# A change to a kernel

A Trainium2 kernel in raw Bass. Each change is traced through the code before it is run; then its result is given, and at the end why.

## The inputs

From the reference program:

~~~python
kernel_name = 'mk_seq_postln_d1_jaxref_r4_af8b33'
~~~

The reference program's inputs, by name, type and shape:

~~~text
L0_attn_x: float32 [8, 1024, 256]
L0_attn_Wq1: float32 [256, 256]
L0_attn_Wq2: float32 [256, 256]
L0_attn_Wk1: float32 [256, 256]
L0_attn_Wk2: float32 [256, 256]
L0_attn_Wv: float32 [512, 256]
L0_attn_Wc: float32 [256, 512]
L0_attn_gn_w: float32 [32]
L0_attn_gn_b: float32 [32]
L0_attn_gamma: float32 [32]
L0_attn_lq1: float32 [16, 1, 1]
L0_attn_lk1: float32 [16, 1, 1]
L0_attn_lq2: float32 [16, 1, 1]
L0_attn_lk2: float32 [16, 1, 1]
L0_ffn_wqkv: float32 [2, 256, 1536]
L0_ffn_q_scale: float32 [2, 64]
L0_ffn_k_scale: float32 [2, 64]
L0_ffn_wo: float32 [2, 512, 256]
L0_ffn_ln_g: float32 [2, 256]
L0_ffn_ln_b: float32 [2, 256]
L0_ffn_w1: float32 [2, 256, 1364]
L0_ffn_b1: float32 [2, 1364]
L0_ffn_w2: float32 [2, 682, 256]
L0_ffn_b2: float32 [2, 256]
~~~

## The kernel

This version passes the check below. Parts that the changes do not touch are left out, as marked.

~~~python
import math
from contextlib import ExitStack
import concourse.bass as bass
from concourse import mybir
F32 = mybir.dt.float32
F32R = mybir.dt.float32r
BF16 = mybir.dt.bfloat16
ALU = mybir.AluOpType
ACT = mybir.ActivationFunctionType
AX_X = mybir.AxisListType.X
P = 128
EPS = 1e-5
# ... lines 13 to 16 left out
VC = 2 * HS
# ... lines 18 to 24 left out
LAYERS = 2
LHEADS = 8
LD = 64
WIN = 8
HID = 682
HB = 6
HLAST = HID - (HB - 1) * P
HPAIR = 64 + HLAST
NORM_SHIFT = 10
def done(n):
    return n + START
def sent(n):
    return 16 * n + START
# ... lines 38 to 78 left out
def fbank(m, use):
    return 2 if (m + use) % 2 else 7
V_USE = (0, 5, 12, 18)
def score_cols(hp, n):
    return slice(hp % 2 * 256, hp % 2 * 256 + n)
# ... lines 84 to 88 left out
def program(nc, d, nb):
    assert nb % 2 == 0
    with ExitStack() as ctx:
        top = [nc.sbuf_base]
        places = {}
        def sb(name, shape, dt):
            n = 2 if dt == BF16 else 4
            for x in shape[1:]:
                n *= x
            at = (top[0] + 31) // 32 * 32
            top[0] = at + n
            places[name] = at
            return nc.alloc_sbuf_tensor_at(name, shape, dt, offset=at)
        def low_of(tile, name, shape):
            return nc.alloc_sbuf_tensor_at(name, shape, F32R, offset=places[tile])
        def over(tile, name, shape):
            return nc.alloc_sbuf_tensor_at(name, shape, F32, offset=places[tile])
        def sem(name):
            s = ctx.enter_context(nc.semaphore(name))
            counters.append(s)
            return s
        counters = []
        ps = ctx.enter_context(nc.psum_tensor("ps", [P, 8, 512], F32))
# ... lines 112 to 163 left out
        wql = low_of("wqkv0", "wql", [P, 2, 1536])
# ... lines 165 to 183 left out
        vt = sb("vt", [P, 2, 512], F32)
        ptw = sb("ptw", [P, 4, 4, P], F32)
        oth = sb("oth", [P, 4, 512], F32R)
        otl = sb("otl", [P, 4, 512], F32R)
        cn = sb("cn", [P, 2, 512], F32)
        sqf = sb("sqf", [P, 2, 512], F32)
        cnl = low_of("cn", "cnl", [P, 2, 512])
        cnh = low_of("sqf", "cnh", [P, 2, 512])
        both = sb("both", [P, 2, 512], F32)
        assert top[0] <= base_late, top[0]
        top[0] = base_late
        wo = sb("wo", [P, 4, 256], F32)
        wol = low_of("wo", "wol", [P, 4, 256])
        woh = sb("woh", [P, 4, 256], F32R)
        xh = sb("xh", [P, 2, 2, P], F32R)
        xl = sb("xl", [P, 2, 2, P], F32R)
        w1 = sb("w1", [P, 2, 2 * HB - 1, P], F32)
# ... lines 201 to 213 stand in the diff
        sqx = sb("sqx", [P, 2, 512], F32)
        wqkv = [wqkv0, over("xf", "wqkv1", [P, 2, 1536])]
        assert places["sqx"] + 4096 == places["xf"] + 12288
        rlx = sb("rlx", [P, 512], F32)
        assert top[0] <= nc.sbuf_top, top[0]
        const_ready = sem("const_ready")
        w_ready = sem("w_ready")
        x_ready = [sem(f"x_ready{i}") for i in range(4)]
        ident_ready = sem("ident_ready")
        lam_ready = sem("lam_ready")
        proj_full = sem("proj_full")
        high_done = sem("high_done")
        rest_done = sem("rest_done")
        mid_done = sem("mid_done")
        low_done = sem("low_done")
        v_done = sem("v_done")
        op_ready = [sem(f"op_ready{u}") for u in range(UNROLL)]
# ... lines 231 to 270 left out
        w2_ready = sem("w2_ready")
# ... lines 272 to 307 left out
        xsum_done = sem("xsum_done")
        ssum_done = sem("ssum_done")
        fm_full = sem("fm_full")
        fc_done = sem("fc_done")
        fs_done = sem("fs_done")
        fv_full = sem("fv_full")
        fl_done = sem("fl_done")
        fr_done = sem("fr_done")
        fn_done = sem("fn_done")
        ch_done = sem("ch_done")
        cl_done = sem("cl_done")
        bw_full = sem("bw_full")
        b1_done = sem("b1_done")
        w1h_done = sem("w1h_done")
        w1l_done = sem("w1l_done")
        g_full = sem("g_full")
        gv_done = sem("gv_done")
        a_full = sem("a_full")
# ... lines 326 to 331 stand in the diff
        xf_sum = sem("xf_sum")
        xfc_sum = sem("xfc_sum")
        lm_full = sem("lm_full")
        lc_done = sem("lc_done")
        lq_done = sem("lq_done")
        lqc_sum = sem("lqc_sum")
        lvar_full = sem("lvar_full")
        ll_done = sem("ll_done")
        lr_done = sem("lr_done")
        last_done = sem("last_done")
        storedf = sem("storedf")
        TENSORS_A = 6
        ALL = nb * HEADS
        SLOTS_ALL = AHEAD + (ALL - 2) * SLOTS + 1
        ITER = nb * LAYERS
        LAST = ITER * WIN
        FIRST = 2 * nb * (LAYERS - 1)
# ... lines 349 to 351 left out
        def _(sp):
# ... lines 353 to 358 left out
            def load_x(b):
                for half in range(2):
                    if b >= 2:
                        sp.wait_ge(z_done, done((b - 2) * 4 + 2 * half + 2))
                    cols = slice(half * 512, half * 512 + 512)
                    sp.dma_start(xt[:, b % 2, :, cols], d["x"][b, :, :, cols].rearrange("c p t -> p c t")).then_inc(x_ready[b % 2 * 2 + half], 16)
            def store_x(b):
                for half in range(2):
                    cols = slice(half * 512, half * 512 + 512)
                    sp.wait_ge(norm_done, done(b * 2 + half + 1))
                    sp.dma_start(d["sx"][b, :, :, cols].rearrange("c p t -> p c t"), z[:, :, cols]).then_inc(stored[half], 16)
# ... lines 370 to 385 left out
            def values_out(g):
# ... lines 387 to 392 left out
                rows = slice(VC * (h % 4), VC * (h % 4 + 1))
                sp.dma_start(ya[rows, h // 4, :], wy[64:96, h % 2, :]).then_inc(y_ready[h % 2], 16)
                sp.dma_start(yb[rows, :], wy[96:128, h % 2, :]).then_inc(y_ready[h % 2], 16)
# ... lines 396 to 399 left out
            def load(lb, half):
# ... lines 401 to 403 left out
                if lb >= nb:
                    sp.wait_ge(storedb[half], sent(lb - nb + 1))
                sp.dma_start(xs[:, :, 1 + half * 512:513 + half * 512],
                             d["sx"][lb, :, :, half * 512:half * 512 + 512].rearrange("c p t -> p c t")).then_inc(xs_ready[half], 16)
            def load_second_phase():
                for u in range(UNROLL):
                    sp.wait_ge(op_ready[u], sent(12 * ALL // UNROLL))
                for half in range(2):
                    sp.wait_ge(stored[half], sent(1))
# ... lines 413 to 440 left out
            for half in range(2):
                sp.wait_ge(stored[half], sent(nb))
            def load_first(m):
                n = m - FIRST
                b, half = divmod(n, 2)
                if n:
                    sp.wait_ge(storedf, sent(n))
# ... lines 448 to 472 left out
            fill(b1, "b1", 0, b1_ready)
            fill(w2, "w2", 0, w2_ready)
# ... lines 475 to 479 left out
            for lb in range(ITER):
# ... lines 481 to 484 left out
                if lb == nb:
# ... lines 486 to 489 left out
                    sp.wait_ge(hh_done, done(lb * 2 * HB))
                    fill(w1, "w1", 1, w1_ready)
                    fill(b1, "b1", 1, b1_ready)
                if lb:
                    hand_over(2 * lb - 1)
                if lb == nb:
                    fill(w2, "w2", 1, w2_ready)
# ... lines 497 to 504 left out
            sp.wait_ge(storedf, sent(HALVES - FIRST))
        @block.tensor
        def _(pe):
            pe.wait_ge(w_ready, sent(TENSORS_A))
# ... lines 509 to 525 left out
            def project_qk(b, k, bank, kcs):
                c, n, half = k // 8, k % 8 // 2, k % 2
                if kcs[0] == 0:
                    pe.wait_ge(x_ready[b % 2 * 2 + half], sent(b // 2 + 1))
# ... lines 530 to 534 left out
            def project_v(b, n, bank, blocks):
                j, t = n // 2, n % 2
                if blocks[0] == 0:
                    pe.wait_ge(x_ready[b % 2 * 2 + t], sent(b // 2 + 1))
# ... lines 539 to 544 left out
            def project_out(b, n, bank, fs):
                oc, half = n % 2, n // 2
                for f in fs:
                    pe.wait_ge(yn_done, done(b * 4 + f + 1))
                    mmi = in_columns(bank, 0, 512, wc[:, f, oc * P:(oc + 1) * P],
# ... lines 550 to 588 left out
            def piece(g, k, slot):
                r, c0, w, _ = PIECES[k % 12]
                u, i = g % UNROLL, k // 12
                if k == 0:
                    pe.wait_ge(op_ready[u], sent((g - u) * 3 + 12))
# ... lines 594 to 602 left out
            def scores(g, kb, i):
                u = g % UNROLL
                if kb == 0:
                    if g:
                        extra_read(g - 1, i)
                    if i == 0:
                        pe.wait_ge(mrow_ready, sent(2 * g + 2))
# ... lines 610 to 706 left out
            def tail_out(n, f):
                b, oc, half = nb - 1, n % 2, n // 2
# ... lines 709 to 715 left out
                mmi = pe.matmul(ps[:, TAIL_BANK[n], :], wc[:, f, oc * P:(oc + 1) * P],
# ... lines 717 to 732 left out
            def project(W, n, bank, kc):
                cols = slice(n * 512, n * 512 + 512)
                if kc == 0 and W % (nb * WIN) == 0:
                    pe.wait_ge(wql_done, done(W // (nb * WIN) * 3 + n + 1))
                for i, (v, w) in enumerate(((xh, wqh), (xl, wqh), (xh, wql))):
                    mmi = pe.matmul(ps[:, bank, :], v[:, W % 2, kc, :], w[:, kc, cols],
# ... lines 739 to 753 left out
            def values(W, kc):
                m, c = half_of(W), W % 4
                if kc == 0:
# ... lines 757 to 771 left out
                    if m >= 0 and c == 3:
                        pe.wait_ge(hh_done, done(m * HB + 4))
                mmi = project(W, 2, fbank(m, V_USE[c]), kc)
# ... lines 775 to 793 left out
            def scores(W, hp):
# ... lines 795 to 803 left out
                for q in range(2):
                    rows = slice(64 * q, 64 * q + 64)
                    pe.matmul(ps[:, 4 + q, score_cols(hp, n)], qp[rows, hp, :],
                              kp[rows, hp, :, :].rearrange("p a k -> p (a k)")[:, 0:n], start=True, stop=True).then_inc(s_full, 1)
# ... lines 808 to 834 left out
            def attention_out(m, oc, fs, beside):
                if m < 0:
                    for f in fs:
                        tail_out(oc, f)
                    return
                if oc == 0 and fs[0] == 0:
# ... lines 841 to 844 left out
                if oc == 1 and fs[0] == 0:
# ... lines 846 to 849 left out
                cols = slice(oc * P, (oc + 1) * P)
                for f in fs:
                    for n, (w, v) in enumerate(((woh, oth), (woh, otl), (wol, oth))):
                        mmi = pe.matmul(ps[:, fbank(m, 1 + oc), :], w[:, f, cols], v[:, f, :],
# ... lines 854 to 856 left out
            def mean(m):
# ... lines 858 to 862 left out
                pe.matmul(ps[:, fbank(m, 3), :], mean_w[:], both[:, 0, :], start=True, stop=True).then_inc(fm_full, 1)
            def variance(m):
# ... lines 865 to 869 left out
                pe.matmul(ps[:, fbank(m, 4), :], mean_w[:], both[:, 1, :], start=True, stop=True).then_inc(fv_full, 1)
# ... lines 871 to 885 left out
            def weigh_bias(l):
                pe.wait_ge(lnp_ready, sent(l + 1))
                pe.wait_ge(w1_ready, sent(l + 1))
# ... lines 889 to 893 left out
            def inner(m, out, j, cols, kc, wait):
                if wait:
                    pe.wait_ge(ch_done, done(2 * m + kc + 1))
                pe.matmul(out, w1h[:, kc, j, cols], cnh[:, kc, :], start=kc == 0, stop=False)
                pe.matmul(out, w1l[:, kc, j, cols], cnh[:, kc, :], start=False, stop=False)
                if wait:
                    pe.wait_ge(cl_done, done(2 * m + kc + 1))
                return pe.matmul(out, w1h[:, kc, j, cols], cnl[:, kc, :], start=False, stop=kc == 1)
            def gate(m, j, beside, kcs=(0, 1)):
# ... lines 903 to 920 left out
                for kc in kcs:
                    if j < HB - 1:
                        mmi = inner(m, ps[:, fbank(m, 6 + j), :], j, slice(0, P), kc, j == 0)
                    else:
                        mmi = inner(m, ps[0:HPAIR, fbank(m, 6 + j), :], 2 * HB - 2, slice(0, HPAIR), kc, False)
                if kcs[-1] == 1:
                    mmi.then_inc(g_full, 1)
            def hidden(m, j, beside, kcs=(0, 1)):
                if m < 0:
                    if j == 0:
                        for kc in kcs:
                            tail_variance(1, kc)
                    return
                if kcs[0] == 1:
                    pass
                elif j == 0:
                    pe.wait_ge(gv_done, done(m * HB + 6))
                elif j == 1:
                    if beside:
                        pe.wait_ge(vt_done, done(4 * m + 7))
                else:
                    pe.wait_ge(hh_done, done(m * HB + j - 1))
                for kc in kcs:
                    mmi = inner(m, ps[:, fbank(m, 13 + j), :], HB - 1 + j, slice(0, P), kc, False)
                if kcs[-1] == 1:
                    mmi.then_inc(a_full, 1)
            def ffn_out(m, oc, js, beside):
# ... lines 948 to 961 stand in the diff
                m, c = half_of(W), W % 4
                if c == 0:
                    queries(W + 1, 0)
                    queries(W + 1, 1)
                    scores(W, 2)
                    scores(W, 3)
                    transpose_p(W, 0)
                    keys(W + 1, 0)
                    keys(W + 1, 1)
                    values(W, 0)
                    values(W, 1)
                    if W % (nb * WIN) == 4:
                        weigh_bias(W // (nb * WIN))
                    attention_out(m, 0, (0,), True)
                    transpose_p(W, 1)
                    attention_out(m, 0, (1,), True)
                    attention_out(m, 0, (2,), True)
# ... lines 979 to 1105 left out
            for oc in range(2):
                attention_out(m, oc, range(4), False)
# ... lines 1108 to 1115 left out
            for oc in range(2):
                ffn_out(m, oc, range(HB), False)
# ... lines 1118 to 1120 left out
        def _(act):
            act.wait_ge(w_ready, sent(TENSORS_A))
# ... lines 1123 to 1126 left out
            def high(b, k, bank):
                c, n, half = k // 8, k % 8 // 2, k % 2
                if b and k % 8 == 0:
                    for u in range(UNROLL):
                        last = (b - 1) * HEADS + 8 * c + 4 + u
                        act.wait_ge(op_ready[u], sent((last - u) * 3 + 12))
                act.wait_ge(proj_full, done(b * QKV_SLOTS + (k if k < 8 else k + 8) + 1))
                act.activation(part[:, 0, n, c, half * 512:half * 512 + 512], ps[:, bank, :], ACT.Copy).then_inc(high_done, 1)
            def middle(b, k):
                c, n, half = k // 8, k % 8 // 2, k % 2
                act.wait_ge(rest_done, done(b * 16 + k + 1))
                act.activation(part[:, 1, n, c, half * 512:half * 512 + 512], rest[:, k % 2, :], ACT.Copy).then_inc(mid_done, 1)
            def keep_v(b, n, bank):
# ... lines 1140 to 1143 left out
                act.activation(va[:, group % VGROUPS, 4 * t:4 * t + 4, :],
                               ps[:, bank, :].rearrange("p (k e) -> p k e", e=P), ACT.Copy).then_inc(v_done, 1)
# ... lines 1146 to 1167 left out
            def copy_out(g, half):
# ... lines 1169 to 1171 left out
                act.activation(ev[:, half * 512:half * 512 + 512], ps[:, 4 + half, :], ACT.Copy).then_inc(ev_done, 1)
# ... lines 1173 to 1213 left out
            def split_wqkv(l, n):
                if n == 0:
                    act.wait_ge(wq_ready[l], sent(1))
                if l and n == 0:
                    act.wait_ge(qk_full, done(nb * WIN))
                if l and n == 2:
                    act.wait_ge(v_full, done(nb * WIN))
                cols = slice(n * 512, n * 512 + 512)
                act.activation(wqh[:, :, cols], wqkv[l][:, :, cols], ACT.Copy).then_inc(wqh_done, 1)
            for g in range(ALL):
# ... lines 1224 to 1228 left out
                if g == ALL - 1:
                    split_wqkv(0, 0)
# ... lines 1231 to 1236 left out
                if g == ALL - 1:
                    split_wqkv(0, 1)
# ... lines 1239 to 1241 left out
                if g == ALL - 1:
                    split_wqkv(0, 2)
# ... lines 1244 to 1265 left out
            def values(W):
                act.wait_ge(v_full, done(W + 1))
                act.wait_ge(o_full, done(W * 4))
                act.activation(vt[:, W % 2, :], ps[:, fbank(half_of(W), V_USE[W % 4]), :], ACT.Copy).then_inc(vt_done, 1)
            def place_q(W):
# ... lines 1271 to 1273 left out
                act.activation(qp[:, :, :], ps[:, 3, :].rearrange("p (a k) -> p a k", a=4), ACT.Copy).then_inc(t_read, 1)
            def place_k(W):
# ... lines 1276 to 1278 left out
                act.activation(kp[:, :, W % 2, :], ps[:, 3, :].rearrange("p (a k) -> p a k", a=4), ACT.Copy).then_inc(t_read, 1)
# ... lines 1280 to 1286 left out
            def place_p(W, hp):
# ... lines 1288 to 1290 left out
                act.activation(ptw[:, hp, :, :].rearrange("p (q a) k -> p q a k", q=2)[:, :, 0:n, :],
                               ps[:, 3, :].rearrange("p (q a k) -> p q a k", q=2, a=2)[:, :, 0:n, :],
                               ACT.Copy).then_inc(t_read, 1)
            def split_wo(l):
                act.wait_ge(wo_ready, sent(l + 1))
                act.activation(woh[:, :, :], wo[:, :, :], ACT.Copy).then_inc(woh_done, 1)
            def heads_high(W):
# ... lines 1298 to 1301 left out
                act.activation(oth[:, :, c * P:(c + 1) * P], ps[:, 6, :].rearrange("p (a q) -> p a q", a=4),
                               ACT.Copy).then_inc(oh_done, 1)
# ... lines 1304 to 1311 left out
            def inverse_deviation(m):
# ... lines 1313 to 1318 left out
                act.activation(rlf[:, :], ps[:, fbank(m, 4), :], ACT.Ln, bias=eps_c[:, 0:1]).then_inc(fl_done, 1)
                act.wait_ge(fl_done, done(m + 1))
                act.activation(rlf[:, :], rlf[:, :], ACT.Exp, scale=-0.5).then_inc(fr_done, 1)
            def inputs_high(m):
                if m < 0:
                    return
                for kc in range(2):
                    act.wait_ge(fn_done, done(2 * m + kc + 1))
                    act.activation(cnh[:, kc, :], cn[:, kc, :], ACT.Copy).then_inc(ch_done, 1)
            def split_w1(l):
                act.wait_ge(lnp_ready, sent(l + 1))
                act.wait_ge(w1_ready, sent(l + 1))
                for kc in range(2):
                    act.activation(w1h[:, kc, :, :], w1[:, kc, :, :], ACT.Copy, scale=lnp[:, 0, kc:kc + 1]).then_inc(w1h_done, 1)
            def final_squares(m):
                n = m - FIRST
                if n < 0:
                    return
                act.wait_ge(lc_done, done(n + 1))
                act.wait_ge(lqc_sum, done(n))
                act.activation(sqx[:, :, :], xf[:, :, :], ACT.Square).then_inc(lq_done, 1)
            def final_inverse(m):
                n = m - FIRST
                if n < 0:
                    return
                act.wait_ge(lvar_full, done(n + 1))
                act.wait_ge(last_done, done(n))
                act.activation(rlx[:, :], ps[:, 6, :], ACT.Ln, bias=eps_c[:, 0:1]).then_inc(ll_done, 1)
                act.wait_ge(ll_done, done(n + 1))
                act.activation(rlx[:, :], rlx[:, :], ACT.Exp, scale=-0.5).then_inc(lr_done, 1)
            def gate_out(m, j):
                if m < 0:
# ... lines 1351 to 1357 stand in the diff
                                   bias=b1[:, j:j + 1]).then_inc(gv_done, 1)
                else:
                    act.activation(gb_[0:HPAIR, j, :], ps[0:HPAIR, fbank(m, 6 + j), :], ACT.Identity,
                                   bias=b1[0:HPAIR, 2 * HB - 2:2 * HB - 1]).then_inc(gv_done, 1)
            def gelu_table(m):
                if m >= 0:
                    act.preload_act_table_set("gelu_and_others")
            def gelu(m, j):
                if m < 0:
                    return
                act.wait_ge(gv_done, done(m * HB + j + 1))
                if j < HB - 1:
# ... lines 1370 to 1375 stand in the diff
            def attend(W):
                m, c = half_of(W), W % 4
                if c == 0:
                    exps(W, 0)
                    exps(W, 1)
                    place_p(W, 0)
                    exps(W, 2)
                    exps(W, 3)
                    squares(W + 1)
                    values(W)
                    place_p(W, 1)
                    inverse_norms(W + 1)
                    place_p(W, 2)
                    place_p(W, 3)
                    if W % (nb * WIN) == 4:
                        split_w1(W // (nb * WIN))
                    place_q(W + 1)
# ... lines 1393 to 1395 left out
                elif c == 1:
# ... lines 1397 to 1399 left out
                    place_p(W, 0)
                    squares(W + 1)
                    inputs_high(m)
                    inverse_norms(W + 1)
                    values(W)
                    place_p(W, 1)
                    exps(W, 2)
                    gate_out(m, 0)
                    gate_out(m, 1)
                    exps(W, 3)
                    place_p(W, 2)
                    gate_out(m, 2)
                    place_p(W, 3)
                    gate_out(m, 3)
                    place_q(W + 1)
                    place_k(W + 1)
                    heads_high(W)
# ... lines 1417 to 1422 stand in the diff
                    exps(W, 0)
                    exps(W, 1)
                    squares(W + 1)
                    final_inverse(m - 1)
                    place_p(W, 0)
                    values(W)
                    inverse_norms(W + 1)
                    gelu_table(m)
                    gelu(m, 0)
                    gelu(m, 1)
                    gelu(m, 2)
                    gelu(m, 3)
                    gelu(m, 4)
                    gelu(m, 5)
# ... lines 1437 to 1448 stand in the diff
                    if m < 0:
                        log_variance(nb - 1, 1, TAIL_VAR[1])
                        inverse_deviation_z(nb - 1, 1)
# ... lines 1452 to 1457 stand in the diff
                    inverse_norms(W + 1)
                    values(W)
                    place_p(W, 1)
                    exps(W, 3)
                    place_p(W, 2)
                    place_p(W, 3)
                    place_q(W + 1)
                    place_k(W + 1)
                    heads_high(W)
                    if W % (nb * WIN) == 3:
                        split_wo(W // (nb * WIN))
                    if W == nb * WIN - 1:
                        split_wqkv(1, 2)
            squares(0)
            inverse_norms(0)
            over_time(nb * 4 - 1)
            place_q(0)
            place_k(0)
            for W in range(LAST):
                attend(W)
            m = half_of(LAST)
            final_squares(m - 1)
            squared_deviations(m)
            final_inverse(m - 1)
            inverse_deviation(m)
            inputs_high(m)
            for j in range(HB):
                gate_out(m, j)
            gelu_table(m)
# ... lines 1487 to 1492 stand in the diff
        def _(dve):
            dve.memset(mc[:, :, :, :], NEG).then_inc(const_ready, 1)
            dve.memset(kt[96:128, :, :, :], -1.0).then_inc(const_ready, 1)
            dve.wait_ge(w_ready, sent(TENSORS_A))
            dve.tensor_copy(ident_b[:], identf[:]).then_inc(ident_ready, 1)
            dve.tensor_tensor(lam_t[:, :, :], lam_in[:, 0:2, :], lam_in[:, 2:4, :], ALU.mult).then_inc(lam_ready, 1)
            dve.wait_ge(lam_ready, done(2))
            dve.tensor_scalar(lam_t[:, :, :], lam_t[:, :, :], 1.0, None, ALU.add).then_inc(lam_ready, 1)
            dve.wait_ge(lam_ready, done(3))
            dve.reciprocal(lam_t[:, :, :], lam_t[:, :, :]).then_inc(lam_ready, 1)
            dve.wait_ge(lam_ready, done(4))
            dve.tensor_tensor(lam_t[:, 0, :], lam_t[:, 1, :], lam_t[:, 0, :], ALU.subtract).then_inc(lam_ready, 1)
            dve.wait_ge(lam_ready, done(5))
            dve.tensor_scalar(nlam[:, :, :], lam_t[:, 0, :].unsqueeze(2).broadcast_to([P, HEADS, VC]),
                              -LAMBDA_INIT, None, ALU.add).then_inc(lam_ready, 1)
            dve.tensor_tensor(gsc[:, :], gnp[:, 0:2], gnp[:, 2:3].broadcast_to([P, 2]), ALU.mult).then_inc(lam_ready, 1)
            dve.wait_ge(lam_ready, done(7))
            dve.tensor_scalar(gsc[:, :], gsc[:, :], 1.0 - LAMBDA_INIT, None, ALU.mult).then_inc(lam_ready, 1)
            dve.wait_ge(lam_ready, done(8))
            dve.wait_ge(const_ready, done(8))
            def residual(b, k, bank):
# ... lines 1514 to 1519 left out
                dve.tensor_tensor(rest[:, k % 2, :], ps[:, bank, :], part[:, 0, n, c, half * 512:half * 512 + 512],
                                  ALU.subtract).then_inc(rest_done, 1)
            def add_x(b, n, bank):
                oc, cols = n % 2, slice(n // 2 * 512, n // 2 * 512 + 512)
                dve.wait_ge(out_full, done(b * 4 + n + 1))
                if b:
                    dve.wait_ge(stored[n // 2], sent(b))
                dve.tensor_tensor(z[:, oc, cols], ps[:, bank, :], xt[:, b % 2, oc, cols], ALU.add).then_inc(z_done, 1)
            def centre_z(b, half, bank):
                zh = z[:, :, half * 512:half * 512 + 512]
                dve.wait_ge(mean_full, done(b * 2 + half + 1))
                dve.tensor_tensor(zh, zh, ps[:, bank, :].unsqueeze(1).broadcast_to([P, 2, 512]),
                                  ALU.subtract).then_inc(cen_done, 1)
            def divide_z(b, half):
                zh = z[:, :, half * 512:half * 512 + 512]
                dve.wait_ge(rs_done, done(b * 2 + half + 1))
                dve.tensor_tensor(zh, zh, rla[:, half, :].unsqueeze(1).broadcast_to([P, 2, 512]), ALU.mult).then_inc(norm_done, 1)
# ... lines 1537 to 1552 left out
            def two_parts(g, slot):
# ... lines 1554 to 1558 left out
                dve.tensor_tensor(nm[:, 1, :, :], mm[:, :, :], nm[:, 0, :, :], ALU.subtract).then_inc(nm_done, 1)
            def copy_maxima(g, slot):
                dve.wait_ge(max_full, done(slot + 1))
                if g:
                    dve.wait_ge(mrow_ready, sent(2 * g))
                dve.tensor_copy(mt[:, :], psb[0:32, bank_of(slot), 0:P]).then_inc(max_free, 1)
            def normalise_head(g):
                dve.wait_ge(rb_done, done(g + 1))
                if g >= 2:
                    dve.wait_ge(y_ready[g % 2], sent(g - g % 2))
                dve.tensor_tensor(wy[64:128, g % 2, :], ev[0:64, :], rb, ALU.mult).then_inc(wy_done, 1)
            def sum_group(J):
                for p in range(2):
                    dve.wait_ge(y_ready[p], sent(4 * J + 4))
# ... lines 1573 to 1579 left out
            def over_time(J):
                j = J % 4
                of = slice(j, j + 1)
                dve.wait_ge(gr_done, done(J + 1))
                dve.tensor_scalar(ga[:, of], gl[:, of], gsc[:, 0:1], None, ALU.mult).then_inc(ga_done, 1)
                dve.wait_ge(ga_done, done(J + 1))
                dve.tensor_tensor(gb[:, of], mv[:, of, 0], ga[:, of], ALU.mult).then_inc(gt_done, 1)
                dve.wait_ge(gt_done, done(J + 1))
                dve.tensor_scalar(gb[:, of], gb[:, of], -1.0, gsc[:, 1:2], ALU.mult, ALU.add).then_inc(gb_done, 1)
                dve.wait_ge(gb_done, done(J + 1))
                dve.tensor_scalar(ya[:, j, :], ya[:, j, :], ga[:, of], gb[:, of], ALU.mult, ALU.add).then_inc(yn_done, 1)
# ... lines 1591 to 1646 left out
            def scale_table(l, lo, n):
                t = tab[:, lo:lo + n, :, :].rearrange("p w a e -> p w (a e)")
                s = scl[:, l, :, :].rearrange("p a e -> p (a e)")
                dve.tensor_tensor(t, t, s.unsqueeze(1).broadcast_to([P, n, 4 * LD]), ALU.mult).then_inc(tab_done, 1)
            dve.wait_ge(tab_ready, sent(2))
# ... lines 1652 to 1654 left out
            def norms(W):
# ... lines 1656 to 1661 left out
                dve.tensor_scalar(rn[:, :], rn[:, :], 1e-24, float(2 ** (2 * NORM_SHIFT)),
                                  ALU.max, ALU.mult).then_inc(ssc_done, 1)
            def rotate_own(W):
# ... lines 1665 to 1674 left out
                dve.tensor_tensor(ra[:, :, :, :], src, t[:, :, 0:1, :].broadcast_to([P, 2, LHEADS, LD]),
                                  ALU.mult).then_inc(ra_done, 1)
            def rotate_other(W):
# ... lines 1678 to 1683 left out
                for lo, frm in ((0, 32), (32, 0)):
                    dve.tensor_tensor(rr[:, :, :, lo:lo + 32], src[:, :, :, frm:frm + 32],
                                      t[:, :, 1:2, lo:lo + 32].broadcast_to([P, 2, LHEADS, 32]),
                                      ALU.mult).then_inc(ra_done, 1)
            def combine(W):
# ... lines 1689 to 1696 left out
                dve.tensor_tensor(r3, r3, nt[:, :].unsqueeze(2).broadcast_to([P, 2 * LHEADS, LD]),
                                  ALU.mult).then_inc(rot_done, 1)
# ... lines 1699 to 1707 left out
            def normalise(W, hp):
# ... lines 1709 to 1712 left out
                dve.tensor_tensor(sm[:, hp, :, 0:n], sm[:, hp, :, 0:n],
                                  sumw[:, hp, :].unsqueeze(2).broadcast_to([P, 2, n]), ALU.mult).then_inc(p_ready, 1)
            def heads_out(W):
                if W < 0:
                    return
                cols = slice(W % 4 * P, W % 4 * P + P)
                dve.wait_ge(oh_done, done(W + 1))
                dve.tensor_tensor(otl[:, :, cols], ps[:, 6, :].rearrange("p (a q) -> p a q", a=4), oth[:, :, cols],
                                  ALU.subtract).then_inc(o_read, 1)
            def residual(m, oc):
                if m < 0:
                    add_x(nb - 1, oc, TAIL_BANK[oc])
                    return
                if m == 0 and oc == 0:
                    dve.wait_ge(edge_ready, done(1))
                at = slice(1 + m % 2 * 512, 513 + m % 2 * 512)
                dve.wait_ge(wo_full, done(2 * m + oc + 1))
                dve.tensor_tensor(xm[:, oc, at], ps[:, fbank(m, 1 + oc), :], xs[:, oc, at], ALU.add).then_inc(xm_done, 1)
            def centre(m):
# ... lines 1732 to 1737 left out
                for kc in range(2):
                    dve.tensor_tensor(cn[:, kc, :], xm[:, kc, at - kc:at - kc + 512], ps[:, fbank(m, 3), :],
                                      ALU.subtract).then_inc(fc_done, 1)
            def divide(m):
# ... lines 1742 to 1745 left out
                for kc in range(2):
                    dve.tensor_tensor(cn[:, kc, :], cn[:, kc, :], rlf[:, :], ALU.mult).then_inc(fn_done, 1)
            def add_bias(l):
                dve.wait_ge(b1_ready, sent(l + 1))
                dve.wait_ge(bw_full, done(l + 1))
                dve.tensor_tensor(b1[:, :], ps[:, 6, 0:2 * HB - 1], b1[:, :], ALU.add).then_inc(b1_done, 1)
            def split_w1(l):
                for kc in range(2):
                    dve.wait_ge(w1h_done, done(2 * l + kc + 1))
                    dve.scalar_tensor_tensor(w1l[:, kc, :, :], w1[:, kc, :, :], lnp[:, 0, kc:kc + 1], w1h[:, kc, :, :],
                                             ALU.mult, ALU.subtract).then_inc(w1l_done, 1)
            def final_add(m):
# ... lines 1758 to 1760 left out
                dve.wait_ge(xo_done, done(2 * m + 2))
                dve.wait_ge(xf_ready, sent(n + 1))
                dve.tensor_tensor(xf[:, :, :], xo[:, :, :], xf[:, :, :], ALU.add).then_inc(xf_sum, 1)
            def final_centre(m):
                n = m - FIRST
                if n < 0:
                    return
                dve.wait_ge(lm_full, done(n + 1))
                dve.tensor_tensor(xf[:, :, :], xf[:, :, :], ps[:, 6, :].unsqueeze(1).broadcast_to([P, 2, 512]),
                                  ALU.subtract).then_inc(lc_done, 1)
            def final_normalise(m):
                n = m - FIRST
                if n < 0:
                    return
                dve.wait_ge(lr_done, done(n + 1))
                dve.tensor_tensor(xf[:, :, :], xf[:, :, :], rlx[:, :].unsqueeze(1).broadcast_to([P, 2, 512]),
                                  ALU.mult).then_inc(last_done, 1)
# ... lines 1778 to 1792 stand in the diff
                lb, half = divmod(m, 2)
                if oc == 0:
                    dve.wait_ge(b2_ready, sent(m // (2 * nb) + 1))
                    if m <= FIRST:
                        dve.wait_ge(storedb[1 - half], sent((m + 1) // 2))
                    else:
                        dve.wait_ge(xf_sum, done(m - FIRST))
                dve.wait_ge(w2_full, done(2 * m + oc + 1))
                dve.scalar_tensor_tensor(xo[:, oc, :], ps[:, fbank(m, 19 + oc), :], b2[:, oc:oc + 1],
                                         xm[:, oc, 1 + half * 512:513 + half * 512], ALU.add, ALU.add).then_inc(xo_done, 1)
            def attend(W):
                m, c = half_of(W), W % 4
                if c == 0:
                    largest(W, 0)
                    largest(W, 1)
                    heads_out(W - 1)
                    normalise(W, 0)
# ... lines 1810 to 1847 left out
                elif c == 2:
# ... lines 1849 to 1868 left out
                    if W == nb * WIN - 2 or W == nb * WIN + 2:
                        n = W // (nb * WIN)
                        dve.wait_ge(tab_ready, sent(3 + n))
# ... lines 1872 to 1919 left out
        def _(pool):
# ... lines 1921 to 1931 left out
            def low_parts(b, k):
                c, n, half = k // 8, k % 8 // 2, k % 2
                pool.wait_ge(mid_done, done(b * 16 + k + 1))
                pool.tensor_tensor(part[:, 2, n, c, half * 512:half * 512 + 512], rest[:, k % 2, :],
                                   part[:, 1, n, c, half * 512:half * 512 + 512], ALU.subtract).then_inc(low_done, 1)
            def place_values(g):
# ... lines 1938 to 1943 left out
                pool.tensor_tensor(vs[:, g % 2, :, :], v, nlam[:, h:h + 1, :].broadcast_to([P, 8, VC]),
                                   ALU.mult).then_inc(vs_ready, 1)
# ... lines 1946 to 1954 left out
            def window_step(kb):
                if kb == 1:
                    for u in range(UNROLL):
                        pool.wait_ge(op_ready[u], sent(12 * ALL // UNROLL))
# ... lines 1959 to 1974 left out
            def split_wqkv(l, n):
                cols = slice(n * 512, n * 512 + 512)
                pool.wait_ge(wqh_done, done(l * 3 + n + 1))
                pool.tensor_tensor(wql[:, :, cols], wqkv[l][:, :, cols], wqh[:, :, cols], ALU.subtract).then_inc(wql_done, 1)
            for g in range(ALL):
                for kb in range(8):
# ... lines 1981 to 1990 left out
                    if g == ALL - 1 and kb in (2, 4, 6):
                        split_wqkv(0, kb // 2 - 1)
            def combine(W):
                pool.wait_ge(rn_done, done(W + 1))
                pool.wait_ge(rot_done, done(W))
                pool.tensor_tensor(nt[:, :], rn2[:, :], rn2[:, :], ALU.mult).then_inc(nt_done, 1)
                pool.wait_ge(nt_done, done(W * 4 + 1))
                pool.tensor_tensor(nt[:, :], nt[:, :], rn[:, :], ALU.mult).then_inc(nt_done, 1)
                pool.wait_ge(nt_done, done(W * 4 + 2))
                pool.tensor_scalar(nt[:, :], nt[:, :], -0.5, 1.5, ALU.mult, ALU.add).then_inc(nt_done, 1)
                pool.wait_ge(nt_done, done(W * 4 + 3))
                pool.tensor_tensor(nt[:, :], nt[:, :], rn2[:, :], ALU.mult).then_inc(nt_done, 1)
            def sum_channels(m):
                at = 1 + m % 2 * 512
                pool.wait_ge(xm_done, done(2 * m + 2))
                pool.wait_ge(fm_full, done(m))
                pool.tensor_tensor(both[:, 0, :], xm[:, 0, at:at + 512], xm[:, 1, at - 1:at + 511], ALU.add).then_inc(xsum_done, 1)
            def sum_squares(m):
                pool.wait_ge(fs_done, done(m + 1))
                pool.wait_ge(fv_full, done(m))
                pool.tensor_tensor(both[:, 1, :], sqf[:, 0, :], sqf[:, 1, :], ALU.add).then_inc(ssum_done, 1)
            def inputs_low(m):
# ... lines 2013 to 2018 stand in the diff
                    return
                pool.wait_ge(xf_sum, done(n + 1))
                pool.wait_ge(lm_full, done(n))
                pool.tensor_tensor(bothf[:, 0, :], xf[:, 0, :], xf[:, 1, :], ALU.add).then_inc(xfc_sum, 1)
            def final_sum_squares(m):
                n = m - FIRST
                if n < 0:
                    return
                pool.wait_ge(lq_done, done(n + 1))
                pool.wait_ge(lvar_full, done(n))
                pool.tensor_tensor(bothf[:, 1, :], sqx[:, 0, :], sqx[:, 1, :], ALU.add).then_inc(lqc_sum, 1)
            def split_wo(l):
                pool.wait_ge(woh_done, done(l + 1))
                pool.tensor_tensor(wol[:, :, :], wo[:, :, :], woh[:, :, :], ALU.subtract).then_inc(wol_done, 1)
            def split_x(W):
                if W >= LAST:
                    return
                lb, w = divmod(W, WIN)
                if w % 4 == 0:
                    pool.wait_ge(xs_ready[w // 4], sent(lb + 1))
                if W >= 2:
                    pool.wait_ge(v_full, done(W - 1))
                for kc in range(2):
                    at = w * P + 1 - kc
                    i = pool.tensor_copy(xh[:, W % 2, kc, :], xs[:, kc, at:at + P])
                i.then_inc(xh_done, 1)
                pool.wait_ge(xh_done, done(W + 1))
                for kc in range(2):
                    at = w * P + 1 - kc
                    i = pool.tensor_tensor(xl[:, W % 2, kc, :], xs[:, kc, at:at + P], xh[:, W % 2, kc, :], ALU.subtract)
                i.then_inc(xl_done, 1)
            pool.wait_ge(z_done, done((nb - 1) * 4))
            pool.wait_ge(k2_ready, done(3))
            split_x(0)
            split_x(1)
            combine(0)
            for W in range(LAST):
# ... lines 2056 to 2069 stand in the diff
                    pool.memset(xm[:, :, 0:1], 0.0).then_inc(edge_ready, 1)
                if W % (nb * WIN) == 3:
                    split_wo(W // (nb * WIN))
                if m >= 0 and W % 4 == 0:
                    final_channels(m - 1)
                    sum_channels(m)
# ... lines 2076 to 2087 stand in the diff
    f = np.float32
    n = WIN * P
    half = np.arange(0, LD, 2, dtype=f)
    inv = f(1.0) / f(10000.0) ** (half / f(LD))
    t = np.arange(n, dtype=f)
    ang = t[:, None] * inv[None, :]
    base = (half + f(0.4 * LD)) / f(1.4 * LD)
    decay = base[None, :].astype(f) ** ((t - n // 2) / f(64.0))[:, None]
    cos, sin = np.cos(ang), np.sin(ang)
    up = f(2.0 ** NORM_SHIFT)
    rows = [np.concatenate([cos, cos], 1) * np.concatenate([decay, decay], 1) * f(8.0) * up,
            np.concatenate([-sin, sin], 1) * np.concatenate([decay, decay], 1) * f(8.0) * up,
            np.concatenate([cos, cos], 1) / np.concatenate([decay, decay], 1) * up,
            np.concatenate([-sin, sin], 1) / np.concatenate([decay, decay], 1) * up]
    tab = np.stack(rows, 1).astype(f)
    return tab.reshape(WIN, P, 4, LD).transpose(1, 0, 2, 3)
def layouts(inp):
    import numpy as np
    f = {k.removeprefix("L0_"): np.asarray(v) for k, v in inp.items()}
    out = {}
    nb = f["attn_x"].shape[0]
# ... lines 2109 to 2125 left out
    tiles[..., 2 * HB - 2, 0:HLAST] = w1[:, :, :, 0, last:]
    tiles[..., 2 * HB - 2, 64:HPAIR] = w1[:, :, :, 1, last:]
    out["w1"] = flat(tiles.transpose(0, 2, 1, 3, 4))
    w2 = np.pad(f["ffn_w2"], [(0, 0), (0, HB * P - HID), (0, 0)])
    out["w2"] = flat(w2.reshape(LAYERS, HB, P, 256).transpose(0, 2, 1, 3))
    b1 = f["ffn_b1"].reshape(LAYERS, 2, HID)
    bias = np.zeros((LAYERS, 2 * HB - 1, P), np.float32)
    bias[:, 0:HB - 1] = b1[:, 1, :last].reshape(LAYERS, HB - 1, P)
    bias[:, HB - 1:2 * HB - 2] = b1[:, 0, :last].reshape(LAYERS, HB - 1, P)
    bias[:, 2 * HB - 2, 0:HLAST] = b1[:, 0, last:]
    bias[:, 2 * HB - 2, 64:HPAIR] = b1[:, 1, last:]
    out["b1"] = flat(bias.transpose(0, 2, 1))
# ... lines 2138 to 2145 left out
_INS = ["x", "wqk", "wv", "wc", "gnp", "lam", "identf", "wqkv", "wo", "w1", "w2", "b1", "b2", "lnp", "scl", "tabc"]
# ... lines 2147 to 2153 left out
    nb = laid["x"].shape[0]
# ... lines 2155 to 2164 left out
~~~

## The check

Each version is built for the chip and then run in the instruction-level simulator with its race detector on. The run must end, and the outputs must be finite and agree with the reference within bounds. A version can fail by a data race, a semaphore race, a deadlock, NaN or inf, wrong values, a read of memory that it has not written, or a refusal by the build. The simulator fills memory that was never written with NaN and refuses most reads of bytes that still belong to an earlier tile.

## Change 1, to the kernel above

~~~diff
--- before.py
+++ after.py
@@ -201,13 +201,16 @@
         w1l = low_of("w1", "w1l", [P, 2, 2 * HB - 1, P])
         w1h = sb("w1h", [P, 2, 2 * HB - 1, P], F32R)
         w2 = sb("w2", [P, HB, 256], F32)
+        w2l = low_of("w2", "w2l", [P, HB, 256])
+        w2h = sb("w2h", [P, HB, 256], F32R)
         lnp = sb("lnp", [P, 2, 2], F32)
         b1 = sb("b1", [P, 2 * HB - 1], F32)
         b2 = sb("b2", [P, 2], F32)
         xm = sb("xm", [P, 2, 1025], F32)
         gb_ = sb("gates", [P, HB, 512], F32)
         glast = sb("glast", [HLAST, 512], F32)
-        hh = sb("hh", [P, HB, 512], F32)
+        hhl = low_of("gates", "hhl", [P, HB, 512])
+        hhh = sb("hhh", [P, HB, 512], F32R)
         xo = sb("xo", [P, 2, 512], F32)
         xf = sb("xf", [P, 2, 512], F32)
         bothf = sb("bothf", [P, 2, 512], F32)
@@ -326,6 +329,10 @@
         ge_done = sem("ge_done")
         hh_done = sem("hh_done")
         w2_full = sem("w2_full")
+        hhh_done = sem("hhh_done")
+        hhl_done = sem("hhl_done")
+        w2h_done = sem("w2h_done")
+        w2l_done = sem("w2l_done")
         xo_done = sem("xo_done")
         storedb = [sem(f"storedb{h}") for h in range(2)]
         xf_ready = sem("xf_ready")
@@ -948,14 +955,18 @@
                 if m < 0:
                     return
                 if oc == 0 and js[0] == 0:
-                    pe.wait_ge(w2_ready, sent(m // (2 * nb) + 1))
-                    pe.wait_ge(hh_done, done(m * HB + 6))
+                    pe.wait_ge(w2l_done, done(m // (2 * nb) + 1))
+                    pe.wait_ge(hh_done, done(m * HB + 5))
                 if oc == 1 and js[0] == 0 and beside:
                     pe.wait_ge(vt_done, done(4 * m + 8))
                 for j in js:
                     rows = slice(0, P if j < HB - 1 else HLAST)
-                    mmi = pe.matmul(ps[:, fbank(m, 19 + oc), :], w2[rows, j, oc * P:(oc + 1) * P], hh[rows, j, :],
-                                    start=j == 0, stop=j == HB - 1)
+                    out, cols = ps[:, fbank(m, 19 + oc), :], slice(oc * P, (oc + 1) * P)
+                    if oc == 0:
+                        pe.wait_ge(hhl_done, done(m * HB + j + 1))
+                    pe.matmul(out, w2h[rows, j, cols], hhh[rows, j, :], start=j == 0, stop=False)
+                    pe.matmul(out, w2l[rows, j, cols], hhh[rows, j, :], start=False, stop=False)
+                    mmi = pe.matmul(out, w2h[rows, j, cols], hhl[rows, j, :], start=False, stop=j == HB - 1)
                 if js[-1] == HB - 1:
                     mmi.then_inc(w2_full, 1)
             def attend(W):
@@ -1351,7 +1362,7 @@
                     return
                 if j == 0:
                     act.wait_ge(b1_done, done(m // (2 * nb) + 1))
-                    act.wait_ge(hh_done, done(m * HB))
+                    act.wait_ge(w2_full, done(2 * m))
                 act.wait_ge(g_full, done(m * HB + j + 1))
                 if j < HB - 1:
                     act.activation(gb_[:, j, :], ps[:, fbank(m, 6 + j), :], ACT.Identity,
@@ -1370,6 +1381,15 @@
                     act.activation(gb_[:, j, :], gb_[:, j, :], ACT.Gelu).then_inc(ge_done, 1)
                 else:
                     act.activation(glast[:, :], gb_[64:HPAIR, j, :], ACT.Gelu).then_inc(ge_done, 1)
+            def inner_high(m, j):
+                if m < 0:
+                    return
+                rows = slice(0, P if j < HB - 1 else HLAST)
+                act.wait_ge(hh_done, done(m * HB + j + 1))
+                act.activation(hhh[rows, j, :], gb_[rows, j, :], ACT.Copy).then_inc(hhh_done, 1)
+            def split_w2(l):
+                act.wait_ge(w2_ready, sent(l + 1))
+                act.activation(w2h[:, :, :], w2[:, :, :], ACT.Copy).then_inc(w2h_done, 1)
             def exp_table(m):
                 if m >= 0:
                     act.preload_act_table_set("natural_log_exp_and_others")
@@ -1417,6 +1437,8 @@
                     gate_out(m, 4)
                     gate_out(m, 5)
                     final_squares(m - 1)
+                    if W % (nb * WIN) == 5:
+                        split_w2(W // (nb * WIN))
                     if m < 0:
                         squares_z(nb - 1, 1)
                 elif c == 2:
@@ -1437,12 +1459,17 @@
                     exp_table(m)
                     exps(W, 2)
                     exps(W, 3)
+                    inner_high(m, 0)
                     place_p(W, 1)
+                    inner_high(m, 1)
+                    inner_high(m, 2)
                     place_p(W, 2)
                     place_p(W, 3)
                     place_q(W + 1)
                     place_k(W + 1)
                     heads_high(W)
+                    inner_high(m, 3)
+                    inner_high(m, 4)
                     if W == nb * WIN - 2:
                         split_wqkv(1, 0)
                         split_wqkv(1, 1)
@@ -1452,6 +1479,7 @@
                 else:
                     exps(W, 0)
                     exps(W, 1)
+                    inner_high(m, 5)
                     exps(W, 2)
                     place_p(W, 0)
                     squares(W + 1)
@@ -1487,6 +1515,8 @@
             for j in range(HB):
                 gelu(m, j)
             exp_table(m)
+            for j in range(HB):
+                inner_high(m, j)
             final_squares(m)
             final_inverse(m)
         @block.vector
@@ -1778,15 +1808,13 @@
             def gated(m, j):
                 if m < 0:
                     return
-                if j == 0:
-                    dve.wait_ge(w2_full, done(2 * m))
                 dve.wait_ge(ge_done, done(m * HB + j + 1))
                 if j < HB - 1:
                     dve.wait_ge(a_full, done(m * (HB - 1) + j + 1))
-                    dve.scalar_tensor_tensor(hh[:, j, :], ps[:, fbank(m, 13 + j), :], b1[:, HB - 1 + j:HB + j], gb_[:, j, :],
+                    dve.scalar_tensor_tensor(gb_[:, j, :], ps[:, fbank(m, 13 + j), :], b1[:, HB - 1 + j:HB + j], gb_[:, j, :],
                                              ALU.add, ALU.mult).then_inc(hh_done, 1)
                 else:
-                    dve.tensor_tensor(hh[0:HLAST, j, :], gb_[0:HLAST, j, :], glast[:, :], ALU.mult).then_inc(hh_done, 1)
+                    dve.tensor_tensor(gb_[0:HLAST, j, :], gb_[0:HLAST, j, :], glast[:, :], ALU.mult).then_inc(hh_done, 1)
             def output(m, oc):
                 if m < 0:
                     return
@@ -2013,6 +2041,15 @@
                 for kc in range(2):
                     pool.wait_ge(ch_done, done(2 * m + kc + 1))
                     pool.tensor_tensor(cnl[:, kc, :], cn[:, kc, :], cnh[:, kc, :], ALU.subtract).then_inc(cl_done, 1)
+            def inner_low(m, j):
+                if m < 0:
+                    return
+                rows = slice(0, P if j < HB - 1 else HLAST)
+                pool.wait_ge(hhh_done, done(m * HB + j + 1))
+                pool.tensor_tensor(hhl[rows, j, :], gb_[rows, j, :], hhh[rows, j, :], ALU.subtract).then_inc(hhl_done, 1)
+            def split_w2(l):
+                pool.wait_ge(w2h_done, done(l + 1))
+                pool.tensor_tensor(w2l[:, :, :], w2[:, :, :], w2h[:, :, :], ALU.subtract).then_inc(w2l_done, 1)
             def final_channels(m):
                 n = m - FIRST
                 if n < 0:
@@ -2056,14 +2093,11 @@
                 m = half_of(W)
                 if m >= 0 and W % 4 == 1:
                     inputs_low(m)
+                if W % 4 == 3:
+                    inner_low(m, 5)
                 if W + 1 < LAST:
                     combine(W + 1)
                 split_x(W + 2)
-                if W == nb * WIN - 2:
-                    split_wqkv(1, 0)
-                    split_wqkv(1, 1)
-                if W == nb * WIN - 1:
-                    split_wqkv(1, 2)
                 if W == 3:
                     for half in range(2):
                         pool.wait_ge(stored[half], sent(nb))
@@ -2076,12 +2110,24 @@
                     sum_squares(m)
                 if m >= 0 and W % 4 == 1:
                     final_sum_squares(m - 1)
+                if W % (nb * WIN) == 5:
+                    split_w2(W // (nb * WIN))
+                if W % 4 == 2:
+                    for j in range(5):
+                        inner_low(m, j)
+                if W == nb * WIN - 2:
+                    split_wqkv(1, 0)
+                    split_wqkv(1, 1)
+                if W == nb * WIN - 1:
+                    split_wqkv(1, 2)
             m = half_of(LAST)
             final_channels(m - 1)
             sum_channels(m)
             final_sum_squares(m - 1)
             sum_squares(m)
             inputs_low(m)
+            for j in range(HB):
+                inner_low(m, j)
             final_channels(m)
             final_sum_squares(m)
 def rotary_tables(np):
~~~

### Trace

1. Hunks in order.
 - SBUF: `w2l` aliases `w2`, `w2h` is new, `hhl` aliases `gates`, and `hhh` replaces `hh`.
 - Semaphores: `hhh_done`, `hhl_done`, `w2h_done`, `w2l_done`.
 - PE `ffn_out`: three matmuls per j; waits become `w2l_done`, `hh_done` +5 and, per j for oc 0, `hhl_done`.
 - Act `gate_out`: the j==0 wait changes from `hh_done` to `w2_full, done(2 * m)`.
 - Act: adds `inner_high` and `split_w2`, with calls in c==1, c==2, c==3 and the tail.
 - Vector `gated`: writes `gb_` in place and drops its `w2_full` wait.
 - Pool: adds `inner_low` and `split_w2`; `split_wqkv(1, *)` moves to the end of the iteration.

2. Space and layout. `hh` and `hhh` are both 6*512*4 = 12288 B, and `w2h` adds 6*256*4 = 6144 B. `base_late` is in a left-out line, so the total cannot be formed. The assert on `sqx` still holds: `sqx` is at xf + 8192, plus 4096 gives xf + 12288. `wqkv1` moves along with `xf`.

3. Could shifted late buffers hit memory that the first phase still uses? `fill(b1...)` and `fill(w2...)` follow `sp.wait_ge(stored[half], sent(nb))`. The `xm` memset on Pool waits `stored` too. `gates` and `hhh` are first written for m = 0, and `w2h` at W = 5. Pool's W == 3 wait and SP's waits place the printed writes after the stores of z. The printed lines show no early use.

4. Halves and windows. `weigh_bias` at W % (nb*WIN) == 4 serves m = 0, and `vt_done, done(4 * m + 8)` is window W = 4m+7. So half m runs in windows 4m+4 to 4m+7, and oc 1 of `ffn_out` follows `values` of the c==3 window.

5. `hh_done` lowered to +5: is the bank free? For m = 0, `fbank(0, 19)` is 7. `hidden` j = 4 uses `fbank(0, 17)` = 7, read by `gated(0, 4)`, the fifth increment. `gated(m, 5)` reads no PSUM. So +5 covers the last reader of the bank. For oc 1, `fbank(0, 20)` = 2 is shared with V_USE 18, covered by `vt_done`. The bank question closes.

6. Data for `ffn_out`. At m = 0, j = 0, PE waits `hhl_done` 1, and at j = 5 it waits 6. Pool increments after reading `gb_` and `hhh`, following `hhh_done`, which Act raised after `hh_done, done(m * HB + j + 1)`. A middle trip m = 1, j = 3 waits 10 at each stage. Increments go one per j in order 0..5: in the loop `inner_low` 0 to 4 runs at W % 4 == 2 and 5 at W % 4 == 3; Act's calls run 0,1,2,3,4,5. The oc 1 matmuls follow oc 0's on PE, whose waits have passed. Apart from the `START` offset, each of these semaphores has a single incrementing engine.

7. In-place alias `hhl` over `gates`. Pool reads `gb_[rows, j, :]` and writes exactly those bytes with equal element size. Act's read is finished by `hhh_done`. The vector write finished before it through `hh_done`. All Pool operands are SBUF, so the Trainium skill's ban on GpSimd in PSUM is respected. `gated` has `gb_` as out and in1, with identical patterns, and one PSUM input, which is within the one-PSUM-input rule.

8. WAR across halves. `gate_out(m, 0)` overwrites `gb_`, whose bytes are `hhl` of m-1. It waits `w2_full, done(2 * m)`, both output groups of m-1. For m = 1 that is 2 increments. The last matmul of oc 1 carries the increment, and the Trainium skill's TensorE page says matmuls complete in program order. Act then later writes `hhh` in `inner_high(m, 0)`, so `hhh` is covered as well. `glast` of m-1 was read by `gated(m-1, 5)`. Act itself waited for that in `inner_high(m-1, 5)`. `gated(m)` without its old wait writes only `gb_`, after `ge_done` of the same half, itself behind the `gate_out` wait.

9. Last j. HLAST = 682 - 640 = 42, HPAIR = 106. `gate_out` writes rows 0:106, `gelu` moves rows 64:106 to `glast[0:42]`, and `gated`, `inner_high`, `inner_low` and the matmuls use rows 0:42. No unwritten row is read. Start partitions of the two SBUF inputs of `gated(5)` are both 0.

10. `w2` split. Act writes `w2h` after `w2_ready, sent(l + 1)`. Pool subtracts after `w2h_done` and writes `w2l` over `w2`, in place. PE waits `w2l_done, done(l+1)`, which also covers `w2h`. `layouts` pads `ffn_w2`, so all 6 blocks are loaded. For layer 1, SP runs `hand_over(2 * lb - 1)` before `fill(w2, "w2", 1, ...)`. The body of `hand_over` is left out. It hands over the output of m = 2nb-1, whose `xo` write waits for `w2_full`. With that, the refill and the new `w2h` follow the last layer-0 matmuls.

11. Can Act at W = 8nb+5 wait for ever on `w2_ready` 2? The fill needs `xo` of m = 2nb-1, produced from W = 8nb+3. `w1` and `b1` of layer 1 are filled earlier in the same SP trip and are needed already at W = 8nb+4. No printed cycle.

12. Deadlock between Act and Pool in c==2. Pool runs `combine(W + 1)` and `split_x(W + 2)` before `inner_low` 0 to 4, so window W+1 is not starved while Pool waits for `inner_high(m, 4)`. At c==3 `inner_low(m, 5)` precedes `combine(W + 1)`. It needs Act's `inner_high(m, 5)`, which is before Act's `squares(W + 1)` and `inverse_norms(W + 1)`, so no cycle is formed there.

13. Deadlock between Act, PE and Vector. Act's `inner_high(m, 3)` and `(m, 4)` sit before the c==3 exps. They need `gated(m, 4)`, which needs `hidden(m, 4)`, which waits `hh_done` +3. That is safe if `hidden(m, 4)` and `gated(m, 4)` precede work that needs `exps` of c==3. Likewise `inner_high(m, 5)` needs `gated(m, 5)` before anything needing `exps(W, 2)`. The PE and Vector schedules for c==2 and c==3 are left out. Printed dependencies show no cycle: `place_q`, `place_k` and `heads_high` of c==2 come before `inner_high(m, 3)`, so the next window's first scores and `heads_out` can run.

14. Does the new `gate_out` wait cycle? It is in c==1 of half m and needs `ffn_out(m-1, 1)`. That in turn needs `vt_done` 4m+4 and `hhl_done` 6m, both from the previous c==3 or earlier. Act has already issued its part of those: the `vt_done` increment and the `inner_high` calls that Pool's `inner_low` waits for.

15. Moved `split_wqkv`. At W = nb*WIN-2 Act emits `inner_high` 3 and 4, then splits 0 and 1. Pool emits `inner_low` 0 to 4, then the same splits, in matching order. At W = nb*WIN-1 Pool's split 2 comes after `inner_low(m, 5)`. The values of W = nb*WIN need it one iteration later. The count l*3+n+1 is unchanged.

16. Tables and tail. `ACT.Copy` is in every set by the Trainium skill's ScalarE page, and `inner_high` comes after `exp_table`. In the tail all six `inner_high` follow all six `gelu`, and Pool has all six `inner_low` before `final_channels(m)`, matching PE's `range(HB)`.

17. Numerics. hi*hi + lo*hi + hi*lo is accumulated in one group: start at j 0, stop at j 5's third matmul. Only the tiny lo*lo term is missing, as in `inner`.

18. Weighing. The riskiest new access is `gate_out` writing over `hhl`, closed by `act.wait_ge(w2_full, done(2 * m))`. What remains open is the unseen interleaving of step 13 and the 6144 B of growth. The forecast is a pass, with deadlock as the main alternative.

Verdict before the run: it passes the check (chance of passing: 79 in 100).

### Result

The version passed the check. It also gave the right result on a Trainium2 chip.

## Why change 1 passed

A near version failed with a data race:

~~~text
PsumBankConflict: PSUM bank conflict (core 0): PE WRITE(ps) and the earlier DVE READ(ps) both use PSUM bank 7, partitions 0-31, and nothing orders them: the earlier instruction is DVE instruction #10813 and engine PE is only synchronized with DVE instructions through #10811.
[cut]
~~~

From that version to this one:

~~~diff
--- before.py
+++ after.py
@@ -957,4 +957,5 @@
                 if oc == 0 and js[0] == 0:
                     pe.wait_ge(w2l_done, done(m // (2 * nb) + 1))
+                    pe.wait_ge(hh_done, done(m * HB + 5))
                 if oc == 1 and js[0] == 0 and beside:
                     pe.wait_ge(vt_done, done(4 * m + 8))
~~~

The easiest break is PSUM bank reuse between the gate stage and the output stage. For odd m, `fbank(m, 19)` is bank 7 (for even m it is bank 2), and so is `fbank(m, 17)`, the bank of `hidden(m, 4)`, which `gated(m, 4)` reads on the Vector engine. `hidden(m, 4)` itself waits only for `hh_done` m*HB+3, that is `gated(m, 2)`. The first new `hhl_done` wait, m*HB+1, reaches back only to `gated(m, 0)`. Neither orders the first `start=j == 0` matmul after `gated(m, 4)`.

`pe.wait_ge(hh_done, done(m * HB + 5))` does: the fifth increment of the half belongs to `gated(m, 4)`, and `gated(m, 5)` reads no PSUM, so five suffice. It also covers `gated(m, 3)`, whose bank `fbank(m, 16)` is that of oc 1.

The near version differs by that line alone. Its message reports a PE write against an earlier DVE read of bank 7, with PE synchronized only through #10811 and the reader at #10813. The reader is likely `gated(m, 4)`; the message names no function. The rule comes from the message and from the PSUM page of the Trainium skill: two engines on one bank and quadrant must be ordered. The data waits per j order the operands, not the bank.

The trace in hindsight. The forecast was right. Step 5 decided it: it matched the bank of `fbank(0, 17)` with that of `fbank(0, 19)` and counted `gated(m, 4)` as the fifth increment. Its bank numbers are false, though: `fbank` returns 2 for an odd sum, so `fbank(0, 19)` and `fbank(0, 17)` are 2, not 7, and `fbank(0, 20)` is 7, not 2. The two banks are swapped throughout, so the matches between uses and the conclusion still hold. Step 18 ranked the overwrite of `hhl` as the riskiest access, while the near run points to the bank reuse that step 5 had closed. The result settles the SBUF total left open in step 2, the interleaving left open in step 13, and the doubt over `hand_over` in steps 10 and 11. Steps 2, 3, 10 and 13 rested partly on left-out lines (`base_late`, early buffers, the body of `hand_over`, the PE and Vector schedules); step 4 inferred the left-out `half_of` from printed counts.

To carry over. When a matmul group's single wait is replaced by finer waits on its operands, check separately that something still orders the first write after the last other-engine read of that PSUM bank, by computing the bank of each earlier use.
